# A change to a kernel

A Trainium2 kernel in raw Bass. Each change is traced through the code before it is run; then its result is given, and at the end why.

## The inputs

From the reference program:

~~~python
kernel_name = 'mk_sandwich_d4_jaxref_r8_2a1848'
~~~

The reference program's inputs, by name, type and shape:

~~~text
L0_attn_x: float32 [16, 256, 128]
L0_attn_v_first: float32 [8, 64, 128]
L0_attn_ln_pre_w: float32 [128]
L0_attn_ln_pre_b: float32 [128]
L0_attn_ln_attn_w: float32 [128]
L0_attn_ln_attn_b: float32 [128]
L0_attn_ln_ffn_w: float32 [128]
L0_attn_ln_ffn_b: float32 [128]
L0_attn_x_r: float32 [128]
L0_attn_x_w: float32 [128]
L0_attn_x_k: float32 [128]
L0_attn_x_v: float32 [128]
L0_attn_x_a: float32 [128]
L0_attn_x_g: float32 [128]
L0_attn_w0: float32 [128]
L0_attn_w1: float32 [128, 64]
L0_attn_w2: float32 [64, 128]
L0_attn_a0: float32 [128]
L0_attn_a1: float32 [128, 64]
L0_attn_a2: float32 [64, 128]
L0_attn_g1: float32 [128, 128]
L0_attn_g2: float32 [128, 128]
L0_attn_k_k: float32 [128]
L0_attn_k_a: float32 [128]
L0_attn_r_k: float32 [16, 8]
L0_attn_W_r: float32 [128, 128]
L0_attn_W_k: float32 [128, 128]
L0_attn_W_v: float32 [128, 128]
L0_attn_W_o: float32 [128, 128]
L0_attn_gn_w: float32 [128]
L0_attn_gn_b: float32 [128]
L0_attn_ffn_x_k: float32 [128]
L0_attn_W_ffn1: float32 [128, 512]
L0_attn_W_ffn2: float32 [512, 128]
L0_ffn_shared_w1: float32 [512, 128]
L0_ffn_shared_b1: float32 [512]
L0_ffn_shared_w2: float32 [128, 512]
L0_ffn_shared_b2: float32 [128]
L0_ffn_router_w: float32 [8, 128]
L0_ffn_router_b: float32 [8]
L0_ffn_spec_w1: float32 [8, 512, 128]
L0_ffn_spec_b1: float32 [8, 512]
L0_ffn_spec_w2: float32 [8, 128, 512]
L0_ffn_spec_b2: float32 [8, 128]
L1_attn_Wqkvg: float32 [512, 128]
L1_attn_bqkvg: float32 [512]
L1_attn_wave_frequency: float32 [16]
L1_attn_wave_damping: float32 [16]
L1_attn_wave_phase: float32 [16]
L1_attn_field_coupling: float32 [16, 16]
L1_attn_Wout: float32 [128, 128]
L1_attn_bout: float32 [128]
L1_ffn_wqkv: float32 [2, 128, 1536]
L1_ffn_q_scale: float32 [2, 64]
L1_ffn_k_scale: float32 [2, 64]
L1_ffn_wo: float32 [2, 512, 128]
L1_ffn_ln_g: float32 [2, 128]
L1_ffn_ln_b: float32 [2, 128]
L1_ffn_w1: float32 [2, 128, 682]
L1_ffn_b1: float32 [2, 682]
L1_ffn_w2: float32 [2, 341, 128]
L1_ffn_b2: float32 [2, 128]
L2_attn_W_in: float32 [128, 2320]
L2_attn_conv_w: float32 [256, 4]
L2_attn_conv_b: float32 [256]
L2_attn_delta_param: float32 [16]
L2_attn_W_gate: float32 [128, 256]
L2_attn_norm_w: float32 [256]
L2_attn_W_out: float32 [256, 128]
L2_ffn_gate_w: float32 [8, 128]
L2_ffn_w1: float32 [512, 8, 128]
L2_ffn_b1: float32 [8, 512]
L2_ffn_w2: float32 [128, 8, 512]
L2_ffn_b2: float32 [8, 128]
L3_attn_norm_scale: float32 [128]
L3_attn_w_in: float32 [128, 644]
L3_attn_conv_weight: float32 [4, 256]
L3_attn_conv_bias: float32 [256]
L3_attn_A_log: float32 [4]
L3_attn_dt_bias: float32 [4]
L3_attn_w_out: float32 [256, 128]
L3_ffn_ln1_weight: float32 [128]
L3_ffn_ln1_bias: float32 [128]
L3_ffn_ln2_weight: float32 [128]
L3_ffn_ln2_bias: float32 [128]
L3_ffn_qkv_weight: float32 [192, 128]
L3_ffn_proj_weight: float32 [128, 128]
L3_ffn_router_weight: float32 [128, 8]
L3_ffn_moe_w1: float32 [8, 128, 256]
L3_ffn_moe_w2: float32 [8, 256, 128]
~~~

## The kernel

This version passes the check below. Parts that the changes do not touch are left out, as marked.

~~~python
from contextlib import ExitStack
import numpy as np
import concourse.bass as bass
from concourse import mybir
F32 = mybir.dt.float32
BF16 = mybir.dt.bfloat16
ALU = mybir.AluOpType
ACT = mybir.ActivationFunctionType
AX = mybir.AxisListType
SEQS, SEQ, C = 16, 256, 128
P = 128
TILES = SEQS * SEQ // P
PAIRS = SEQS // 2
PT = 4
PN = PT * P
EPS = 1e-5
BIG = 1e30
class Core:
    def __init__(self, nc, ctx, dram):
        self.nc, self.ctx, self.dram = nc, ctx, dram
# ... lines 21 to 32 left out
        self.bank = [ctx.enter_context(nc.psum_tensor(f"bank{i}", [P, 512], F32)) for i in range(8)]
    def norm_buffers(self, name, rows, ctx=None):
        return [self.sb(f"{name}_parts", [P, rows, 6], ctx=ctx), self.sb(f"{name}_moments", [P, rows, 2], ctx=ctx),
                self.sb(f"{name}_rstd", [P, rows], ctx=ctx), self.sb(f"{name}_shifted", [P, rows], ctx=ctx)]
    def sb(self, name, shape, dtype=F32, ctx=None):
        return (ctx or self.ctx).enter_context(self.nc.sbuf_tensor(name, shape, dtype))
    def sem(self, name):
        handle = self.nc.alloc_semaphore(name)
        self.semaphores.append(handle)
        return handle
# ... lines 43 to 46 left out
class Norm:
    def __init__(self, core, name, rows, eps, buffers):
        self.core, self.rows, self.eps = core, rows, eps
        self.parts, self.moments, self.rstd, self.shifted = buffers
        self.moments_ready = core.sem(f"{name}_moments_ready")
        self.rstd_ready = core.sem(f"{name}_rstd_ready")
    def find_moments(self, dve, row_of):
        for r in range(self.rows):
            dve.bn_stats(self.parts[:, r, :], row_of(r))
        dve.drain()
        for r in range(self.rows):
            last = dve.bn_aggr(self.moments[:, r, :], self.parts[:, r, :])
# ... lines 59 to 73 left out
    def __init__(self, core, name, keep_rows, turned, last=False, bank=7):
        self.core, self.keep_rows, self.turned, self.last = core, keep_rows, turned, last
# ... lines 76 to 94 left out
        last = dve.tensor_tensor(x, x, core.branch[:], ALU.add)
# ... lines 96 to 132 left out
    nc, dram = core.nc, core.dram
# ... lines 134 to 179 left out
def top_two(core, name, ctx, logits, weights, normalised, act_exp):
# ... lines 181 to 187 left out
    def wide(small):
        return small[:].unsqueeze(2).broadcast_to(shape)
    ranks = order[:].unsqueeze(1).broadcast_to(shape)
    def run(dve):
# ... lines 192 to 194 left out
        for k in range(2):
# ... lines 196 to 208 left out
            if k == 0:
                dve.tensor_copy(picked[:], work[:])
                dve.scalar_tensor_tensor(rest[:], work[:], -BIG, logits[:], ALU.mult, ALU.add)
# ... lines 212 to 228 left out
def moe_block(core, name, tail, shared, bias, normalised, chunks, capacity=None, source_t=None, base=None):
    nc, dram = core.nc, core.dram
    heads = EXPERTS + (1 if shared else 0)
# ... lines 232 to 234 left out
    with ExitStack() as ctx:
# ... lines 236 to 242 left out
        if bias:
# ... lines 244 to 249 left out
        if capacity:
            earlier = core.sb(f"{name}_earlier", [P, P], ctx=ctx)
            ones = core.sb(f"{name}_ones", [P, P], ctx=ctx)
# ... lines 253 to 257 left out
        weights_in = core.sem(f"{name}_weights_in")
# ... lines 259 to 263 left out
        if bias:
# ... lines 265 to 269 left out
        loads = 3 + (2 if bias else 0) + (1 if shared else 0) + (2 if capacity else 0)
# ... lines 271 to 276 left out
        def slot_turn(i, e):
            back = 1 if heads % 2 and e == 0 else 2
            if isinstance(i, int) and i * heads + e < back:
# ... lines 280 to 282 left out
        def _(sp):
# ... lines 284 to 286 left out
            if bias:
# ... lines 288 to 291 left out
            if capacity:
                sp.dma_start(earlier[:], dram["earlier"]).then_inc(weights_in, 16)
                sp.dma_start(ones[:], dram["ones"]).then_inc(weights_in, 16)
        @block.tensor
        def _(pe):
            pe.wait_ge(weights_in, 16 * loads)
# ... lines 298 to 310 left out
            if capacity:
# ... lines 312 to 314 left out
                pe.matmul(hbank[1][:, 0:TILES * EXPERTS], ones[:], flat, start=True,
# ... lines 316 to 318 left out
            def pair(i, has_tail):
                def up(e):
                    for f in range(chunks):
                        n = e * chunks + f
                        if not (isinstance(i, int) and n < 4):
# ... lines 324 to 336 left out
                for e in range(1, heads + 1):
                    if e < heads:
                        up(e)
                    if e == 2 and bias:
# ... lines 341 to 346 left out
                    if e == 1 and bias:
# ... lines 348 to 361 left out
        def _(act):
            act.wait_ge(weights_in, 16 * loads)
            with act.Fori(0, PAIRS // 2) as m:
                for k in range(2):
                    act.wait_ge(logit_rows_up, m * 2 + k + 1)
                    act.wait_ge(logits_up, m * 2)
                    act.activation(logit_rows[:, k, :], rbank[k][0:EXPERTS, :], ACT.Identity,
                                   bias=router_b[:, 0:1] if shared else 0.0).then_inc(logit_rows_down, 1)
            act.wait_ge(exp_asked, 1)
            act.activation(weights[:], weights[:], ACT.Exp).then_inc(exp_done, 1)
            def pair(i, has_tail):
                for e in range(heads):
                    if (turn := slot_turn(i, e)) is not None:
                        act.wait_ge(out_up, turn)
                    for f in range(chunks):
                        n = e * chunks + f
                        act.wait_ge(hidden_up, i * per_pair + n + 1)
                        act.activation(hid[:, e % 2, f, :], hbank[n % 4][:], ACT.Gelu_apprx_tanh,
                                       bias=b1[:, n:n + 1] if bias else 0.0).then_inc(hidden_done, 1)
                    if e == 1 and bias:
# ... lines 382 to 396 left out
        def _(dve):
# ... lines 398 to 405 left out
            if capacity:
                dve.sem_inc(picks_ready, 1)
                dve.wait_ge(weights_in, 16 * loads)
# ... lines 409 to 412 left out
                for e in range(EXPERTS):
                    dve.tensor_tensor_scan(before[:, 1:TILES, e], ones[:, 0:TILES - 1], counts[:, 0:TILES - 1, e], 0.0,
# ... lines 415 to 424 left out
            if bias and shared:
                dve.memset(pair_weights[:], 1.0)
                dve.drain()
            def stage(i):
                if not (isinstance(i, int) and i == 0):
# ... lines 430 to 432 left out
            def pair(i, has_next):
                if bias:
# ... lines 435 to 452 left out
                if bias and has_next:
                    stage(i + 1)
                tail.dve(dve, i)
            if bias:
# ... lines 457 to 460 left out
class TurnedNorm:
    def __init__(self, core, name, ctx, bank, eps=None):
        self.core, self.bank = core, bank
        self.norm = Norm(core, name, PT, core.eps if eps is None else eps, core.norm_buffers(name, PT, ctx))
        self.rows = core.sb(f"{name}_rows", [P, PT, C], ctx=ctx)
# ... lines 466 to 481 left out
    def act(self, act, i, out, scale, shift):
        act.wait_ge(self.turned, i + 1)
        return act.activation(out, self.bank[:], ACT.Identity, bias=shift, scale=scale).then_inc(self.taken, 1)
def attention_over_sequences(core):
    nc, dram = core.nc, core.dram
    HEADS, GROUPS, HD = 16, 4, 8
    PER = HEADS // GROUPS
    GW = (PER + 2) * HD
    LAGS = SEQS
    SCALE = float(1.0 / np.sqrt(HD).astype(np.float32))
    with ExitStack() as ctx:
        qkv = core.sb("attn_qkv", [P, TILES, GROUPS * GW], ctx=ctx)
        scores = core.sb("attn_scores", [P, TILES * HEADS, LAGS], ctx=ctx)
# ... lines 495 to 503 left out
        weights_in = core.sem("attn_weights_in")
# ... lines 505 to 558 left out
        with ExitStack() as inner:
# ... lines 560 to 565 left out
            by_head = scores[:].rearrange("p (t h) l -> p t h l", h=HEADS)
# ... lines 567 to 572 left out
            def score_product(eng, n, lag, g):
# ... lines 574 to 576 left out
                return eng.tensor_tensor(product(n, count), queries, keys.broadcast_to([P, count, PER, HD]), ALU.mult)
            def value_product(eng, n, lag, g):
# ... lines 579 to 581 left out
                return eng.tensor_tensor(product(n, count), share_of.broadcast_to([P, count, PER, HD]),
                                         values.broadcast_to([P, count, PER, HD]), ALU.mult)
# ... lines 584 to 598 left out
            def _(act):
                act.wait_ge(exp_asked, 1)
                act.activation(scores[:], scores[:], ACT.Exp).then_inc(exp_done, 1)
            @block.vector
            def _(dve):
                dve.memset(scores[:], -BIG)
# ... lines 605 to 619 left out
                dve.tensor_reduce(top[:], scores[:], AX.X, ALU.max)
                dve.drain()
                dve.tensor_tensor(scores[:], scores[:],
                                  top[:].unsqueeze(2).broadcast_to([P, TILES * HEADS, LAGS]), ALU.subtract)
                dve.drain()
                dve.tensor_scalar(scores[:], scores[:], SCALE, None, ALU.mult)
# ... lines 626 to 628 left out
                dve.tensor_reduce(top[:], scores[:], AX.X, ALU.add)
# ... lines 630 to 648 left out
        with ExitStack() as inner:
# ... lines 650 to 656 left out
            def _(dve):
                share_rows = share[:].rearrange("p (t h) -> p t h", h=HEADS)
                def scale(i):
                    dve.wait_ge(scaled_turned, i)
                    for t in range(PT):
                        last = dve.tensor_tensor(scaled[:, t, :].rearrange("p (h d) -> p h d", d=HD),
                                                 mixed[:, i * PT + t, :].rearrange("p (h d) -> p h d", d=HD),
                                                 share_rows[:, i * PT + t, :].unsqueeze(2).broadcast_to([P, HEADS, HD]),
                                                 ALU.mult)
                    last.then_inc(scaled_ready, 1)
                def pair(i, has_next):
# ... lines 668 to 674 left out
                    if has_next:
                        scale(i + 1)
                    ln2.dve_rows(dve, i, rows)
                scale(0)
# ... lines 679 to 721 left out
class Rms(Norm):
# ... lines 723 to 731 left out
    def scale(self, dve, turn, out_of, row_of):
# ... lines 733 to 736 left out
def ssm_block(core, name, tail, heads, mamba):
    nc, dram = core.nc, core.dram
    INNER, STATE, TAPS = 2 * C, 64, 4
# ... lines 740 to 743 left out
    units = 2 * heads
    SPAN = 3 * P
# ... lines 746 to 756 left out
    with ExitStack() as ctx:
        sb = lambda n, shape, dtype=F32: core.sb(f"{name}_{n}", shape, dtype, ctx=ctx)
        sem = lambda n: core.sem(f"{name}_{n}")
        wx, wdt = sb("wx", [P, INNER]), sb("wdt", [P, heads])
        wbc, wgate = sb("wbc", [P, bc_items, P if not mamba else STATE]), sb("wgate", [P, INNER])
# ... lines 762 to 768 stand in the diff
            x_rows = sb("x_rows", [P, PT, INNER])
            bc = sb("bc", [P, bc_items, PN])
        else:
            x_wide = sb("x_wide", [P, PT, CH, EACH * (P + HD)])
            b_rows, c_rows = sb("b_rows", [P, bc_items // 2, PN]), sb("c_rows", [P, 2, bc_items // 2, PN])
# ... lines 774 to 779 left out
        part16, parts = sb("part16", [heads, PN], BF16), sb("parts", [96, PN], BF16)
        decay, mixer = sb("decay", [P, 2, SPAN]), sb("mixer", [P, 2, SPAN])
# ... lines 782 to 785 left out
        if mamba:
            dt_rows, scores = sb("dt_rows", [P, PT, heads]), sb("scores", [P, SPAN])
# ... lines 788 to 795 left out
            rms_eps = sb("rms_eps", [P, 16])
            rms = Rms(core, f"{name}_rms", PT, rms_eps, core.norm_buffers(f"{name}_rms", PT, ctx))
        weights_in, ready = sem("weights_in"), sem("ready")
        up = sem("work_up")
        down = [sem("work_down_even"), sem("work_down_odd")]
        padded_ready, conv_ready, x_bent = sem("padded_ready"), sem("conv_ready"), sem("x_bent")
# ... lines 802 to 813 stand in the diff
                w, i = late_items.index((kind, n)), i + 1
                if not (isinstance(i, int) and i == PAIRS):
                    w += LATE_AT
            elif isinstance(i, int) and i == 0:
                w = first_items.index((kind, n))
# ... lines 819 to 821 left out
            return i * W - len(late_items) + w, w % 2, i * (W // 2) - 1 + w // 2
        def wait_up(eng, i, kind, n):
            eng.wait_ge(up, place(i, kind, n)[0] + 1)
        @block.sync
        def _(sp):
# ... lines 827 to 834 stand in the diff
            pool.memset(ones_dt[:], 1.0)
            pool.memset(parts[:], 0.0)
            pool.memset(padded[:], 0.0)
            if not mamba:
                pool.memset(x_wide[:], 0.0)
# ... lines 840 to 860 left out
        def _(pe):
            pe.wait_ge(weights_in, 16 * loads)
            pe.wait_ge(folded, 1)
            source = in_rows[:]
            def run_item(i, kind, n):
                _, side, before = place(i, kind, n)
                if not (isinstance(before, int) and before < 1):
# ... lines 868 to 923 left out
            def pair(i, has_late):
                def item(kind, n):
                    run_item(i, kind, n)
                def unit(u):
                    j, h = divmod(u, heads)
                    n = i * units + u
                    s = [j * SEQ, j * SEQ + P]
# ... lines 931 to 943 stand in the diff
                        b, c = bc[0:STATE, 0, :], bc[0:STATE, 1, :]
                        turn_no = i * 2 + j
                        skip = isinstance(i, int) and j < 1
                        need = turn_no
                        gb = gbank[0]
                    else:
                        b, c = b_rows[:, h // 2, :], c_rows[:, h % 2, h // 2, :]
                        skip = isinstance(i, int) and u < 2
                        need = n - 1
                        gb = gbank[u % 2]
                    if not skip:
                        pe.wait_ge(scores_taken, need)
                    pe.matmul(gb[:, 0:SEQ], b[:, s[0]:s[0] + P], c[:, s[0]:s[0] + SEQ], start=True, stop=True)
                    pe.matmul(gb[:, SEQ:SPAN], b[:, s[1]:s[1] + P], c[:, s[1]:s[1] + P], start=True,
                              stop=True).then_inc(scores_up, 1)
                def mix(u):
                    j, h = divmod(u, heads)
                    pe.wait_ge(mixer_done, i * units + u + 1)
                    if h == 0 and not (isinstance(i, int) and j == 0):
                        pe.wait_ge(y_taken, i * 2 + j)
                    m = mixer[:, u % 2, :]
                    if not mamba:
                        c, k = divmod(h, EACH)
                        x = [x_wide[:, 2 * j + t, c, k * P:(k + 1) * P] for t in range(2)]
                        pe.matmul(ybank[:, c * SEQ:(c + 1) * SEQ], x[0], m[:, 0:SEQ], start=(k == 0), stop=False)
                        pe.matmul(ybank[:, c * SEQ + P:(c + 1) * SEQ], x[1], m[:, SEQ:SPAN], start=False,
# ... lines 970 to 975 left out
                    pe.matmul(ybank[:, at[1]], m[:, SEQ:SPAN], x[1], start=False, stop=True).then_inc(y_up, 1)
                if not mamba:
                    pe.wait_ge(staged, i + 1)
                for w, (kind, n) in enumerate(first_items[:-1]):
                    if w == LATE_AT and has_late:
                        late_of(i - 1)
                    item(kind, n)
                pe.wait_ge(parts_ready, i + 1)
# ... lines 984 to 989 stand in the diff
                        unit(u + 1)
                    if u == heads + (0 if mamba else 3):
                        item("turn_y", 0)
                    mix(u)
                    if u == tail_at[3] and has_late and tail.turned:
# ... lines 995 to 1002 left out
        def _(act):
            act.wait_ge(weights_in, 16 * loads)
# ... lines 1005 to 1007 left out
            if mamba:
                act.activation(head_cols[:, 1:2], head_cols[:, 1:2], ACT.Exp).then_inc(soft_ready, 1)
            def pair(i, has_late):
# ... lines 1011 to 1016 left out
                if mamba:
                    bank, sign = take("turn_in", 0)
                    act.activation(in_t[:], bank[:], ACT.Identity, scale=cols[:, 0:1]).then_inc(sign, 1)
                for c in range(CH):
                    bank, sign = take("x", c)
                    act.wait_ge(conv_ready, i * CH)
                    ins = act.activation(padded[:, c, :, TAPS - 1:], bank[:].rearrange("p (j t) -> p j t", j=2),
                                         ACT.Identity)
                    ins.then_inc(sign, 1)
# ... lines 1026 to 1031 left out
                act.activation(bent[:], raw[:], ACT.Abs, bias=head_cols[:, 0:1])
# ... lines 1033 to 1035 left out
                act.activation(bent[:], bent[:], ACT.Exp, scale=-1.0)
                act.drain()
                act.activation(bent[:], bent[:], ACT.Ln, bias=1.0)
                act.drain()
                act.sem_inc(raw_ready, 1)
                for b in bc_order:
# ... lines 1042 to 1045 left out
                    if b == bc_order[0]:
                        act.wait_ge(scores_up, i * (2 if mamba else units))
# ... lines 1048 to 1058 left out
                    bank, sign = take("gate", g)
                    act.wait_ge(y_taken, 2 * i)
                    act.activation(gate[:].rearrange("p t c -> p (t c)")[:, g * PN:(g + 1) * PN], bank[:],
                                   ACT.Silu if mamba else ACT.Sigmoid).then_inc(sign, 1)
                for c in range(CH):
# ... lines 1064 to 1075 stand in the diff
                        turned_y(i, 0)
                    if u == tail_at[3] and has_late and tail.turned:
                        tail.act(act, i - 1)
                if not mamba:
                    square(i, 1)
# ... lines 1081 to 1109 left out
        def _(dve):
            if not mamba:
                dve.memset(c_rows[:], 0.0)
            dve.wait_ge(weights_in, 16 * loads)
# ... lines 1114 to 1122 left out
            def used(i):
                if not (isinstance(i, int) and i == 0):
                    wait_up(dve, i - 1, "turn_x", CH - 1)
            def take_gated(i, j):
                dve.wait_ge(y_up, i * units + (j + 1) * heads)
# ... lines 1128 to 1138 left out
            def take_out(i):
# ... lines 1140 to 1142 left out
                else:
                    rms.scale(dve, i, lambda r: core.branch[:, r, :], lambda r: core.branch[:, r, :])
                dve.drain()
            def pair(i, has_late):
                if mamba:
                    rms.find_moments(dve, lambda r: core.normed[:, i * PT + r, :])
                    used(i)
                    rms.scale(dve, i, lambda r: scaled[:, r, :],
# ... lines 1151 to 1157 left out
                for k in range(TAPS):
                    for c in range(CH):
                        tap = taps[:, c, k:k + 1]
                        shifted = padded[:, c, :, k:k + SEQ]
                        if k == 0:
                            ins = dve.tensor_scalar(conv[:, c], shifted, tap, taps[:, c, TAPS:TAPS + 1],
                                                    ALU.mult, ALU.add)
                        else:
                            ins = dve.scalar_tensor_tensor(conv[:, c], shifted, tap, conv[:, c], ALU.mult, ALU.add)
                        if k == TAPS - 1:
                            ins.then_inc(conv_ready, 1)
                    dve.drain()
                dve.wait_ge(raw_ready, i + 1)
                dve.wait_ge(y_up, i * units)
# ... lines 1172 to 1184 left out
                for part in range(3):
                    dve.tensor_copy(part16[:], cum[:])
                    dve.drain()
                    dve.tensor_copy(parts[32 * part:32 * part + heads, :], part16[:])
# ... lines 1189 to 1198 left out
                if not mamba:
                    dve.wait_ge(scores_up, i * units)
# ... lines 1201 to 1204 left out
                for c in range(CH):
# ... lines 1206 to 1210 left out
                    if mamba:
                        for t in range(PT):
                            each = heads // CH
                            ins = dve.tensor_tensor(out[:, t].rearrange("p (h d) -> p h d", d=HD),
                                                    bank[:, t].rearrange("p (h d) -> p h d", d=HD),
                                                    dt_rows[:, t, c * each:(c + 1) * each].unsqueeze(2).broadcast_to(
                                                        [P, each, HD]), ALU.mult)
                    else:
                        out = x_wide[:, :, c].rearrange("p t (h k) -> p t h k", k=P + HD)[:, :, :, 0:HD]
                        ins = dve.tensor_copy(out, bank.rearrange("p t (h d) -> p t h d", d=HD))
                    ins.then_inc(down[w], 1)
                for u in range(units):
                    j, h = divmod(u, heads)
                    n = i * units + u
                    if not mamba:
                        dve.wait_ge(scores_up, n + 1)
# ... lines 1227 to 1244 stand in the diff
                        if u == tail_at[0]:
                            take_out(i - 1)
                            tail.dve_branch(dve, i - 1)
                        elif u == tail_at[1]:
                            tail.dve_stream(dve, i - 1)
# ... lines 1250 to 1257 left out
def local_layer(core, layer, tail):
    nc, dram = core.nc, core.dram
    name = f"local{layer}"
    HEADS, HD = 8, 64
# ... lines 1262 to 1264 left out
    FC = -(-HID // P)
    HALF = C // 2
    WINDOWS = SEQ // 64
# ... lines 1268 to 1273 left out
    def live(s):
        return not isinstance(s, int) or 0 <= s < SEQS
    def frame_items(s):
        return [[item for item in slot if live(s + ahead_of[item])] for slot in frame_slots]
    def frame_base(s):
        if isinstance(s, int):
# ... lines 1280 to 1288 left out
    def occurs(kind, step):
        return not isinstance(step, int) or 0 <= step - pairs_back[kind] < PAIRS
    def items_at(items, step):
        return [kind for kind in items if occurs(kind, step)]
    def taken_before(items, step):
        if isinstance(step, int):
# ... lines 1295 to 1303 left out
    with ExitStack() as ctx:
        sb = lambda n, shape, dtype=F32: core.sb(f"{name}_{n}", shape, dtype, ctx=ctx)
        sem = lambda n: core.sem(f"{name}_{n}")
# ... lines 1307 to 1310 left out
        ident16, masks = sb("ident16", [P, P], BF16), sb("masks", [P, WINDOWS * P], BF16)
# ... lines 1312 to 1327 left out
        weights_in, tables_ready = sem("weights_in"), sem("tables_ready")
# ... lines 1329 to 1340 left out
        loads = 9
        block = ctx.enter_context(nc.Block())
        def wait_from(eng, semaphore, count):
            if not (isinstance(count, int) and count < 1):
# ... lines 1345 to 1369 left out
        def _(sp):
# ... lines 1371 to 1375 left out
            sp.dma_start(ident16[:], dram["identity16"]).then_inc(weights_in, 16)
            sp.dma_start(masks[:], dram["window"]).then_inc(weights_in, 16)
        @block.tensor
        def _(pe):
            pe.wait_ge(weights_in, 16 * loads)
            def item(s, j, what):
                n = a_number(s, what)
                of = s + ahead_of[what]
                bank = abank[(n if isinstance(n, int) else a_number(2, what)) % 2]
                at = (j + ahead_of[what]) % 2
                wait_from(pe, a_down, n - 1)
                if what[0] in "mv":
                    m = int(what[1])
                    t, part = (m, 2) if what[0] == "v" else divmod(m, 2)
# ... lines 1390 to 1392 left out
                else:
                    t, part = divmod(int(what[1]), 2)
# ... lines 1395 to 1399 left out
            def scores(i, u):
                j, c = divmod(u, CH)
# ... lines 1402 to 1406 left out
                pe.matmul(bank[:], ident16[:], masks[:], start=True, stop=False)
# ... lines 1408 to 1422 left out
            def mix(i, u):
                j, c = divmod(u, CH)
# ... lines 1425 to 1479 left out
            def slot(i, u, has_next):
                j, h = divmod(u, CH)
                items = frame_items(2 * i + j)[h]
                if has_next or u + 2 < UNITS:
                    scores(*ahead(i, u + 2))
                if not (isinstance(i, int) and i == 0 and u == 0):
# ... lines 1486 to 1498 left out
            scores(0, 0)
            scores(0, 1)
# ... lines 1501 to 1507 left out
        def _(act):
            act.wait_ge(weights_in, 16 * loads)
            act.wait_ge(tables_ready, 1)
            def take(s, j, what):
                n = a_number(s, what)
                bank = abank[(n if isinstance(n, int) else a_number(2, what)) % 2]
# ... lines 1514 to 1523 left out
                elif what[0] == "m":
                    m = int(what[1])
                    t, part = divmod(m, 2)
# ... lines 1527 to 1543 left out
            def probabilities(i, u):
# ... lines 1545 to 1547 left out
                for w in range(WINDOWS):
                    last = act.activation(probs[:, u % 2, w, :], sbank[u % 2][:, w * P:(w + 1) * P], ACT.Exp,
                                          bias=peak[:, u % 2, w:w + 1], accum_out=total[:, u % 2, w:w + 1])
# ... lines 1551 to 1554 left out
            def take_mixed(i, u):
                j, c = divmod(u, CH)
# ... lines 1557 to 1564 left out
            def late(step, u, point):
# ... lines 1566 to 1578 left out
                if kind == "turn_z":
                    act.activation(z_t[:], bank[:], ACT.Identity, bias=cols[:, 1:2],
                                   scale=cols[:, 0:1]).then_inc(down, 1)
# ... lines 1582 to 1584 left out
                else:
                    c = int(kind[1])
                    k = widths[c]
                    act.activation(bent[0:k, c, :], bank[0:k, :], ACT.Identity,
                                   bias=cols[0:k, 2 + FC + c:3 + FC + c]).then_inc(down, 1)
# ... lines 1590 to 1603 left out
            def slot(i, u, has_next):
                j, h = divmod(u, CH)
# ... lines 1606 to 1608 left out
                if not (isinstance(i, int) and i == 0 and u == 0):
# ... lines 1610 to 1630 left out
        def _(pool):
# ... lines 1632 to 1634 left out
            def other_half(s, j, m):
                t, part = divmod(m, 2)
# ... lines 1637 to 1639 left out
                pool.tensor_tensor(
                    turned_part[:, m % 2, :].rearrange("p (h s d) -> p h s d", s=2, d=HD // 2), rows,
                    sines.broadcast_to([P, HEADS, 2, HD // 2]), ALU.mult).then_inc(part_ready, 1)
            def scale(s, j, m):
# ... lines 1644 to 1646 left out
            def normalise(i, u):
                pool.wait_ge(share_ready, i * UNITS + u + 1)
                pool.tensor_tensor(probs[:, u % 2], probs[:, u % 2], total[:, u % 2, :].unsqueeze(2).broadcast_to(
# ... lines 1650 to 1661 left out
            def slot(i, u, has_next):
                j, h = divmod(u, CH)
                powers(i, u)
                products(2 * i + j, j, h)
                if live(2 * i + j + 2):
                    scale(2 * i + j + 2, j, h)
                if has_next or u + 1 < UNITS:
                    normalise(*ahead(i, u + 1))
            for s in range(FIRST, 0):
                for h in range(CH):
                    products(s, s % 2, h)
                    if live(s + 2):
                        scale(s + 2, s % 2, h)
# ... lines 1675 to 1678 left out
        def _(dve):
# ... lines 1680 to 1682 left out
            dve.wait_ge(weights_in, 16 * loads)
# ... lines 1684 to 1700 left out
            def rotate(s, j, m):
                t, part = divmod(m, 2)
# ... lines 1703 to 1705 left out
                dve.tensor_tensor(by_head, by_head, tables[:, part, t, 0, :].unsqueeze(1).broadcast_to(
# ... lines 1707 to 1711 left out
                dve.tensor_tensor(by_head, by_head, size[:, j, t, part, :].unsqueeze(2).broadcast_to(
# ... lines 1713 to 1787 left out
            def slot(i, u, has_next):
                j, h = divmod(u, CH)
# ... lines 1790 to 1804 left out
def wave_block(core, tail):
    nc, dram = core.nc, core.dram
    name = "wave"
    HEADS = 16
# ... lines 1809 to 1811 left out
    PI2 = float(np.float32(np.round((TWO_PI - PI1) * 2 ** 22) / 2 ** 22))
# ... lines 1813 to 1815 left out
    with ExitStack() as ctx:
        sb = lambda n, shape, dtype=F32: core.sb(f"{name}_{n}", shape, dtype, ctx=ctx)
        sem = lambda n: core.sem(f"{name}_{n}")
# ... lines 1819 to 1832 left out
        weights_in, params_in = sem("weights_in"), sem("params_in")
# ... lines 1834 to 1841 left out
        loads = 6
# ... lines 1843 to 1865 left out
        def _(act):
# ... lines 1867 to 1869 left out
            act.activation(stat[:, 0:1], stat[:, 0:1], ACT.Exp, scale=-1.0)
            act.drain()
            act.activation(stat[:, 0:1], stat[:, 0:1], ACT.Ln, bias=1.0).then_inc(exp_done, 1)
            act.wait_ge(exp_asked, 1)
            act.activation(fade[:], time[:], ACT.Exp, scale=stat[:, 1:2])
            act.activation(coupling[:], coupling[:], ACT.Exp)
            act.activation(turns[:], phase[:], ACT.Sin, scale=0.5)
            act.drain()
            act.sem_inc(exp_done, 1)
            act.wait_ge(weights_in, 16 * loads)
            with act.Fori(0, PAIRS) as i:
                for part in range(2):
                    act.wait_ge(up, i * 4 + part + 1)
                    act.wait_ge(taken, i * 4)
                    act.activation(ex[:, part, :], core.bank[part][:], ACT.Exp, bias=cols[:, part:part + 1])
# ... lines 1885 to 1887 left out
                act.activation(gate[:], core.bank[3][:], ACT.Sigmoid, bias=cols[:, 3:4])
# ... lines 1889 to 1912 left out
        def _(pe):
            pe.wait_ge(weights_in, 16 * loads)
# ... lines 1915 to 1970 left out
        def _(dve):
# ... lines 1972 to 2003 left out
            dve.tensor_copy(coupling_wide[:], coupling[:].unsqueeze(2).broadcast_to([HEADS, HEADS, HD])).then_inc(
# ... lines 2005 to 2011 left out
            dve.wait_ge(weights_in, 16 * loads)
# ... lines 2013 to 2066 left out
    nc, dram = core.nc, core.dram
# ... lines 2068 to 2080 left out
        sb = lambda n, shape, dtype=F32, c=ctx: core.sb(f"{name}_{n}", shape, dtype, ctx=c)
        sem = lambda n: core.sem(f"{name}_{n}")
        heads = sb("heads", [P, 3, P])
# ... lines 2084 to 2093 left out
def rwkv_arrays(core, sem, heads, heads_in, kept, arrays, GROUPS, HALF, DECAY):
    nc, dram = core.nc, core.dram
    name = "rwkv"
    with ExitStack() as inner:
# ... lines 2098 to 2100 left out
        rows, pre_rows = attn.rows, isb("pre_rows", [P, 2, C])
# ... lines 2102 to 2110 left out
        decay = [isb(f"decay{s}", [P, PN]) for s in range(2)]
# ... lines 2112 to 2119 left out
        weights_in = sem("weights_in")
# ... lines 2121 to 2169 left out
        def _(pe):
# ... lines 2171 to 2180 left out
            def pair(i, s, has_last=True, has_next=True):
                pe.wait_ge(mix_ready, i + 1)
                for w, kind in enumerate(items):
                    bank = core.bank[w % NB]
                    if not (isinstance(i, int) and i == 0 and w < NB):
# ... lines 2186 to 2219 left out
        def _(act):
# ... lines 2221 to 2226 left out
            def pair(i):
                s = i % 2
                r, w, k, v, b = sent[s]
                def take(kind, out, func, signal=None, rows=P, more=(), **args):
                    n = index[kind]
                    act.wait_ge(up, i * W + n + 1)
                    for other, its_func, its_scale in more:
                        act.activation(other, core.bank[n % NB][0:rows, :], its_func, scale=its_scale)
# ... lines 2235 to 2253 left out
                take("a2", b[:], ACT.Sigmoid, a_ready, bias=cols[:, 9:10])
                take("w2", decay[s][:], ACT.Sigmoid, bias=cols[:, 8:9])
# ... lines 2256 to 2259 left out
                act.activation(decay[s][:], decay[s][:], ACT.Exp, scale=-DECAY)
# ... lines 2261 to 2274 left out
                act.activation(lengths[:], lengths[:], ACT.Exp, scale=-0.5).then_inc(lengths_ready, 1)
# ... lines 2276 to 2289 left out
        def _(dve):
# ... lines 2291 to 2293 left out
            def normalise(i):
# ... lines 2295 to 2298 left out
                dve.tensor_tensor(rows[:], rows[:], pre_rows[:, 0, :].unsqueeze(1).broadcast_to([P, PT, C]), ALU.mult)
                dve.drain()
                dve.tensor_tensor(x1, rows[:], pre_rows[:, 1, :].unsqueeze(1).broadcast_to([P, PT, C]), ALU.add)
# ... lines 2302 to 2315 left out
            def products(q, s):
                r, w, k, v, b = sent[s]
                d = decay[s]
# ... lines 2319 to 2408 left out
def rwkv_scan(core, sem, arrays, mixed_out, out_sent, x_back, x_dram):
# ... lines 2410 to 2415 left out
    CK = 8
    BLOCKS = STEPS // CK
    OUT = 4
    with ExitStack() as inner:
# ... lines 2420 to 2434 left out
        def _(act):
            def stage(m):
# ... lines 2437 to 2443 left out
                def spread(out, array):
                    for h in range(PH):
                        act.activation(out[:, :, h * HD * HD:(h + 1) * HD * HD].rearrange("p c (i j) -> p c i j", j=HD),
                                       array[:, h * HD:(h + 1) * HD, :].rearrange("p j c -> p c j").unsqueeze(2)
                                       .broadcast_to([P, CK, HD, HD]), ACT.Identity)
# ... lines 2449 to 2472 left out
        def _(sp):
            for o in range(BLOCKS // OUT):
                sp.wait_ge(taken, (o + 1) * OUT)
                width = OUT * 2 * CK
                sp.dma_start(mixed_out.rearrange("b (g c) t -> (b g) c t", c=PC)[:, :, o * width:(o + 1) * width],
# ... lines 2478 to 2483 left out
        def _(pe):
            pe.wait_ge(cleared, 1)
            pe.matmul(state_bank[0][:, 0:ST], core.ident[:], nothing[:], start=True, stop=True).then_inc(state_ready, 1)
            def turn_out(m, j, slot):
                if j == 0:
                    pe.wait_ge(shown_ready, (m + 1) * CK)
                    if not (isinstance(m, int) and m < 2):
# ... lines 2491 to 2496 left out
            def steps(m, slot, has_last=True):
                for k in range(CK):
# ... lines 2499 to 2502 left out
                    if not (isinstance(c, int) and c == 0):
# ... lines 2504 to 2524 left out
        def _(pool):
            def add(c, slot, k):
# ... lines 2527 to 2530 left out
                if not (isinstance(c, int) and c < 2):
                    pool.wait_ge(state_ready, c)
                pool.tensor_tensor(out.rearrange("p (a i) j -> p a i j", i=HD),
                                   v.rearrange("p (a i) o -> p a i o", i=HD).broadcast_to(shape),
                                   key.broadcast_to(shape), ALU.mult).then_inc(added_ready, 1)
# ... lines 2536 to 2545 left out
        def _(dve):
            dve.memset(nothing[:], 0.0).then_inc(cleared, 1)
            def steps(m, slot):
                dve.wait_ge(staged, m + 1)
                for k in range(CK):
# ... lines 2551 to 2554 left out
                    dve.tensor_tensor(recalled[:, s], state.unsqueeze(1).broadcast_to([P, 3, ST]), to_sa[:, slot, k],
# ... lines 2556 to 2561 left out
                    for a in range(2):
                        dve.tensor_tensor(
                            removed[:, s, a].rearrange("p (h i j) -> p h i j", h=PH, j=HD),
                            sa[:, a].rearrange("p (h i) -> p h i", i=HD).unsqueeze(3).broadcast_to(shape),
                            rows_of[:, slot, k, a, :].rearrange("p (h j) -> p h j", j=HD).unsqueeze(2).broadcast_to(
                                shape), ALU.mult).then_inc(removed_ready, 1)
                    if k == 0 and not (isinstance(m, int) and m < 2):
                        dve.wait_ge(summed, m - 1)
                    now = dve.tensor_tensor(shown[:, slot, k], state.unsqueeze(1).broadcast_to([P, 2, ST]),
# ... lines 2571 to 2579 left out
def rwkv_out(core, tail, heads, kept, mixed_out, x_back):
    nc, dram = core.nc, core.dram
    name = "rwkv"
    HC = 4
    with ExitStack() as inner:
# ... lines 2585 to 2593 left out
        weights_in, own_in, gate_in = sem2(core, "weights_in"), sem2(core, "own_in"), sem2(core, "gate_in")
# ... lines 2595 to 2662 left out
        def _(act):
            act.wait_ge(weights_in, 64)
            def square(i):
# ... lines 2666 to 2668 left out
                act.activation(spread[:], core.bank[0][:], ACT.Ln, bias=cols[:, 4:5])
                act.drain()
                act.activation(spread[:], spread[:], ACT.Exp, scale=-0.5).then_inc(rooted, 1)
            def pair(i, has_tail, has_next=True):
# ... lines 2673 to 2680 left out
                for f in range(HC):
                    act.wait_ge(hidden_up, i * HC + f + 1)
                    act.activation(relu[:, f, :], core.bank[2 + f][:], ACT.Relu).then_inc(relu_done, 1)
# ... lines 2684 to 2777 left out
def build(nc, dram, out, blocks=("rwkv", "moe0", "wave", "local", "ssm", "moe2", "mamba", "attn3")):
    with ExitStack() as ctx:
# ... lines 2780 to 2786 left out
        if "moe0" in blocks:
            moe_block(core, "moe0", Tail(core, "moe0", keep_rows=False, turned=True), shared=True, bias=True,
# ... lines 2789 to 2801 left out
        if "moe2" in blocks:
            moe_block(core, "moe2", Tail(core, "moe2", keep_rows=True, turned=False), shared=False, bias=True,
# ... lines 2804 to 2808 left out
        if "attn3" in blocks:
            attention_over_sequences(core)
            core.end_of_block()
            moe_block(core, "moe3", Tail(core, "moe3", keep_rows=False, turned=False, last=True), shared=False,
                      bias=False, normalised=True, chunks=2, capacity=capacity, base=core.normed)
# ... lines 2814 to 2820 left out
def arrange(inputs):
# ... lines 2822 to 2824 left out
    out = {
        "identity": np.eye(P, dtype=np.float32),
        "earlier": (t[:, None] < t[None, :]).astype(np.float32),
        "ones": np.ones((P, P), np.float32),
# ... lines 2829 to 2846 left out
    def columns(*names):
        return np.stack([a[n].reshape(-1) for n in names], axis=1)
# ... lines 2849 to 2851 left out
    def ssm(name, w_in, wx, wbc, wgate, wdt, w_out, taps, conv_b, heads, cols, head_cols):
# ... lines 2853 to 2855 left out
        out[f"{name}_wout"] = w_out.reshape(inner // P, P, C).transpose(1, 0, 2)
        out[f"{name}_taps"] = np.concatenate([taps, conv_b[:, None]], axis=1).reshape(inner // P, P, 5).transpose(1, 0, 2)
        out[f"{name}_cols"], out[f"{name}_head_cols"] = cols, head_cols
        row = np.arange(96)
        mine = ((row % 32)[:, None] == np.arange(heads)[None, :])
# ... lines 2861 to 2867 stand in the diff
        np.stack([a["L2_attn_delta_param"]] * 2, axis=1))
    w_in, ns = a["L3_attn_w_in"], a["L3_attn_norm_scale"]
    ssm("mamba", w_in, slice(256, 512), w_in[:, 516:644].reshape(P, 2, 64), w_in[:, 0:256], slice(512, 516),
        a["L3_attn_w_out"], a["L3_attn_conv_weight"].T, a["L3_attn_conv_bias"], 4, np.stack([ns, ns], axis=1),
        np.stack([a["L3_attn_dt_bias"], a["L3_attn_A_log"]], axis=1))
    hd, f32 = 64, np.float32
# ... lines 2874 to 2876 left out
    freqs = np.concatenate([freqs, freqs], axis=1)
    base = (half + f32(0.4 * hd)) / f32(1.4 * hd)
    scale = base[None, :] ** ((pos - SEQ // 2) / f32(32.0))[:, None]
    scale = np.concatenate([scale, scale], axis=1)
    sign = np.where(np.arange(hd) < hd // 2, f32(-1.0), f32(1.0))
    tabs = np.stack([np.stack([np.cos(freqs) * scale * f32(8.0), np.sin(freqs) * sign * scale * f32(8.0)]),
                     np.stack([np.cos(freqs) / scale, np.sin(freqs) * sign / scale])])
    out["rotary"] = tabs.reshape(2, 2, 2, P, hd).transpose(3, 0, 2, 1, 4).astype(f32)
# ... lines 2885 to 2888 left out
    gap = np.concatenate(gaps, axis=1)
    out["window"] = np.where((gap >= 0) & (gap <= 64), 0.0, -BIG).astype(bf16)
    hid = a["L1_ffn_w2"].shape[1]
    fc = -(-hid // P)
    def padded(v):
        return np.concatenate([v, np.zeros((*v.shape[:-1], fc * P - hid), v.dtype)], axis=-1)
    for l in range(2):
# ... lines 2896 to 2898 left out
        both = np.stack([padded(w1[:, :hid]), padded(w1[:, hid:])])
        out[f"local{l}_w1"] = both.reshape(2, C, fc, P).transpose(1, 2, 0, 3)
        out[f"local{l}_w2"] = padded(a["L1_ffn_w2"][l].T).reshape(C, fc, P).transpose(2, 1, 0)
        out[f"local{l}_cols"] = np.concatenate(
            [a["L1_ffn_ln_g"][l][:, None], a["L1_ffn_ln_b"][l][:, None], padded(b1[:hid]).reshape(fc, P).T,
             padded(b1[hid:]).reshape(fc, P).T, a["L1_ffn_b2"][l][:, None]], axis=1)
        own = np.stack([a["L1_ffn_q_scale"][l], a["L1_ffn_k_scale"][l]])
        other = np.concatenate([own[:, hd // 2:], own[:, :hd // 2]], axis=1)
        out[f"local{l}_scales"] = np.stack([own, other], axis=1).reshape(-1)
    out["wave_params"] = np.stack([a["L1_attn_wave_frequency"], a["L1_attn_wave_damping"],
                                   a["L1_attn_wave_phase"], a["L1_attn_wave_phase"]], axis=1)
    out["wave_time"] = np.broadcast_to(pos[None], (16, SEQ))
# ... lines 2911 to 2915 left out
    out["wave_spread"] = (np.arange(16)[:, None] == head[None, :]).astype(f32)
    out["wave_same"] = (channel[:, None] == channel[None, :]).astype(f32)
# ... lines 2918 to 2921 left out
    out["rwkv_wide"] = np.stack([L("W_r"), L("W_k"), L("W_v"), L("g1"), L("g2")], axis=1)
    out["rwkv_low"] = np.stack([L("w1"), L("a1")], axis=1)
    out["rwkv_high"] = np.stack([L("w2"), L("a2")], axis=1)
    same_head = (head[:, None] == head[None, :]).astype(f32)
    out["rwkv_heads"] = np.stack([same_head, np.where(same_head > 0, L("r_k").reshape(-1)[:, None], f32(0.0)),
                                  np.where(same_head > 0, f32(0.125), f32(0.0))], axis=1)
    out["rwkv_out_cols"] = np.concatenate(
        [columns("L0_attn_ln_ffn_w", "L0_attn_ln_ffn_b", "L0_attn_ffn_x_k", "L0_attn_gn_w"), np.full((C, 1), 0.00064, f32)],
        axis=1)
# ... lines 2931 to 2939 left out
    arrays, dram = {}, {}
    for name, array in arrange(inputs).items():
        arrays[f"in_{name}_dram"] = array
        dram[name] = nc.dram_tensor(f"in_{name}_dram", array.shape, mybir.dt.from_np(array.dtype),
                                    kind="ExternalInput").ap()
# ... lines 2945 to 2948 left out
~~~

## The check

Each version is built for the chip and then run in the instruction-level simulator with its race detector on. The run must end, and the outputs must be finite and agree with the reference within bounds. A version can fail by a data race, a semaphore race, a deadlock, NaN or inf, wrong values, a read of memory that it has not written, or a refusal by the build. The simulator fills memory that was never written with NaN and refuses most reads of bytes that still belong to an earlier tile.

## Change 1, to the kernel above

~~~diff
--- before.py
+++ after.py
@@ -762,7 +762,7 @@
         wout, taps, cols = sb("wout", [P, CH, C]), sb("taps", [P, CH, TAPS + 1]), sb("cols", [P, CH])
         head_cols = sb("head_cols", [heads, 2])
         pick, unpick = sb("pick", [96, heads, P], BF16), sb("unpick", [96, heads], BF16)
-        ident16, future = sb("ident16", [P, P], BF16), sb("future", [P, P], BF16)
+        causal, shifts = sb("causal", [P, 3, P]), sb("shifts", [P, PT, heads])
         padded = sb("padded", [P, CH, 2, SEQ + TAPS - 1])
         conv = sb("conv", [P, CH, 2, SEQ])
         if mamba:
@@ -802,12 +802,13 @@
         raw_ready, soft_ready, parts_ready = sem("raw_ready"), sem("soft_ready"), sem("parts_ready")
         delta_ready = sem("delta_ready")
         decay_up, decay_done = sem("decay_up"), sem("decay_done")
+        shifts_up, shifts_taken = sem("shifts_up"), sem("shifts_taken")
         scores_up, scores_taken = sem("scores_up"), sem("scores_taken")
         mixer_done, y_up, y_taken = sem("mixer_done"), sem("y_up"), sem("y_taken")
         out_stored = sem("out_stored")
         gated_ready, folded, squared = sem("gated_ready"), sem("folded"), sem("squared")
         dbank, gbank, ybank, work = core.bank[0:2], core.bank[2:4], core.bank[4], core.bank[5:7]
-        loads = 12
+        loads = 11
         block = ctx.enter_context(nc.Block())
         def place(i, kind, n):
             if (kind, n) in late_items:
@@ -827,8 +828,7 @@
             for to, what in ((wx, "wx"), (wdt, "wdt"), (wbc, "wbc"), (wgate, "wgate"), (wout, "wout"), (taps, "taps"),
                              (cols, "cols"), (head_cols, "head_cols"), (pick, "pick"), (unpick, "unpick"),):
                 sp.dma_start(to[:], dram[f"{name}_{what}"]).then_inc(weights_in, 16)
-            sp.dma_start(ident16[:], dram["identity16"]).then_inc(weights_in, 16)
-            sp.dma_start(future[:], dram["future"]).then_inc(weights_in, 16)
+            sp.dma_start(causal[:], dram["causal"]).then_inc(weights_in, 16)
         @block.gpsimd
         def _(pool):
             pool.memset(rms_eps[:], 1e-6 if mamba else 1.1920928955078125e-07)
@@ -931,13 +931,10 @@
                     bank = dbank[u % 2]
                     if not (isinstance(i, int) and u < 2):
                         pe.wait_ge(decay_done, n - 1)
-                    for col, rows, width in ((0, s[0], SEQ), (SEQ, s[1], P)):
-                        pe.matmul(bank[:, col:col + width], pick[:, h, :], parts[:, rows:rows + width],
-                                  start=True, stop=False)
-                        pe.matmul(bank[:, col:col + width], parts[:, rows:rows + P],
-                                  unpick[:, h:h + 1].broadcast_to([96, width]), start=False, stop=False)
-                        last = pe.matmul(bank[:, col:col + P], ident16[:], future[:], start=False, stop=True)
-                    last.then_inc(decay_up, 1)
+                    if u == 1:
+                        pe.wait_ge(shifts_taken, i + 1)
+                    pe.matmul(bank[:, 0:SEQ], pick[:, h, :], parts[:, s[0]:s[0] + SEQ], start=True,
+                              stop=True).then_inc(decay_up, 1)
                     if mamba and h:
                         return
                     if mamba:
@@ -984,6 +981,12 @@
                 for kind, n in first_items[-3:-1]:
                     _, side, before = place(i, kind, n)
                     pe.wait_ge(down[side], before + 1)
+                if not (isinstance(i, int) and i == 0):
+                    pe.wait_ge(decay_done, i * units)
+                for t in range(PT):
+                    last = pe.matmul(dbank[1][:, t * heads:(t + 1) * heads], parts[:, t * P:(t + 1) * P], unpick[:],
+                                     start=True, stop=True)
+                last.then_inc(shifts_up, 1)
                 unit(0)
                 for u in range(units):
                     if u + 1 < units:
@@ -1064,12 +1067,20 @@
                     act.wait_ge(conv_ready, i * CH + c + 1)
                     flat = conv[:, c].rearrange("p j t -> p (j t)")
                     act.activation(flat, flat, ACT.Silu).then_inc(x_bent, 1)
+                act.wait_ge(shifts_up, i + 1)
+                act.activation(shifts[:].rearrange("p t h -> p (t h)"), dbank[1][:, 0:PT * heads], ACT.Identity)
+                act.drain()
+                act.sem_inc(shifts_taken, 1)
                 for u in range(units):
                     n = i * units + u
+                    j, h = divmod(u, heads)
                     act.wait_ge(decay_up, n + 1)
                     if not (isinstance(i, int) and u < 2):
                         act.wait_ge(mixer_done, n - 1)
-                    act.activation(decay[:, u % 2, :], dbank[u % 2][:, 0:SPAN], ACT.Exp).then_inc(decay_done, 1)
+                    act.activation(decay[:, u % 2, 0:SEQ], dbank[u % 2][:, 0:SEQ], ACT.Exp,
+                                   bias=shifts[:, 2 * j, h:h + 1])
+                    act.activation(decay[:, u % 2, SEQ:SPAN], dbank[u % 2][:, P:SEQ], ACT.Exp,
+                                   bias=shifts[:, 2 * j + 1, h:h + 1]).then_inc(decay_done, 1)
                     if u == heads + 1 and not mamba:
                         square(i, 0)
                     if u == heads + (1 if mamba else 4):
@@ -1227,18 +1238,21 @@
                         scored = gbank[u % 2][:, 0:SPAN]
                     elif h == 0:
                         dve.wait_ge(scores_up, i * 2 + j + 1)
-                        dve.tensor_copy(scores[:], gbank[0][:, 0:SPAN]).then_inc(scores_taken, 1)
+                        dve.tensor_tensor(scores[:], gbank[0][:, 0:SPAN], causal[:].rearrange("p k t -> p (k t)"),
+                                          ALU.mult).then_inc(scores_taken, 1)
                         dve.drain()
                     if mamba:
                         scored = scores[:]
                     dve.wait_ge(decay_done, n + 1)
                     if u >= 2:
                         dve.wait_ge(y_up, n - 1)
-                    ins = dve.tensor_tensor(mixer[:, u % 2, :], decay[:, u % 2, :], scored, ALU.mult)
-                    ins.then_inc(mixer_done, 1)
+                    ins = dve.scalar_tensor_tensor(mixer[:, u % 2, :], decay[:, u % 2, :], 1.0, scored, ALU.min, ALU.mult)
                     if not mamba:
                         dve.drain()
                         dve.sem_inc(scores_taken, 1)
+                        on_time = mixer[:, u % 2, :].rearrange("p (k t) -> p k t", t=P)[:, 0::2, :]
+                        ins = dve.tensor_tensor(on_time, on_time, causal[:, 0::2, :], ALU.mult)
+                    ins.then_inc(mixer_done, 1)
                     if u == heads - 1:
                         take_gated(i, 0)
                     if has_late:
@@ -2861,7 +2875,8 @@
         out[f"{name}_pick"] = np.broadcast_to(mine[:, :, None], (96, heads, P)).astype(bf16)
         out[f"{name}_unpick"] = (-mine.astype(np.float32)).astype(bf16)
     out["identity16"] = np.eye(P, dtype=bf16)
-    out["future"] = np.where(t[:, None] <= t[None, :], 0.0, -BIG).astype(bf16)
+    on_time = (t[:, None] <= t[None, :]).astype(np.float32)
+    out["causal"] = np.stack([on_time, np.ones((P, P), np.float32), on_time], axis=1)
     w_in, nw = a["L2_attn_W_in"], a["L2_attn_norm_w"]
     ssm("ssm", w_in, slice(0, 256), w_in[:, 256:2304].reshape(P, 16, P), a["L2_attn_W_gate"], slice(2304, 2320),
         a["L2_attn_W_out"], a["L2_attn_conv_w"], a["L2_attn_conv_b"], 16, nw.reshape(2, P).T,
~~~

### Trace

1. The diff, hunk by hunk.
- Tiles: `ident16` and `future` (256 B each per partition) go. `causal` [P,3,P] F32 (1536 B) and `shifts` [P,PT,heads] F32 (256 B at 16 heads, 64 B at 4) arrive.
- Semaphores `shifts_up` and `shifts_taken` are added; `loads` goes from 12 to 11.
- SP: one `causal` load replaces two loads.
- PE `unit`: six matmuls into `dbank[u % 2]` become one, [P,256]; at `u == 1` there is a wait on `shifts_taken`.
- PE `pair`: a guarded wait on `decay_done`, then four matmuls into `dbank[1]`, then `shifts_up`.
- ACT: `dbank[1]` is copied to `shifts`; the Exp is split in two, each with a bias column.
- DVE: `causal` multiplies, a clamp with `ALU.min`, and `mixer_done` moved.
- Host: `future` becomes `causal`.

2. Loads. The SP loop names ten items (wx, wdt, wbc, wgate, wout, taps, cols, head_cols, pick, unpick). Ten plus `causal` is 11, which equals `loads`, so `weights_in` reaches 176 and each `16 * loads` wait means that all have landed. `identity16` stays in the host dictionary for the local layer. The printed uses of `future` are removed together.

3. Space. Growth is 1792 − 512 = 1280 B for the ssm block and 1088 B for mamba. Some tiles are left out, so no total can be formed; the growth is small.

4. Does the new algebra give the same exponent? Before, the bank held cum[t] − cum[s], plus −BIG where s > t. Now `pick[:, h, :]` against `parts[:, s[0]:s[0] + SEQ]` gives cum[t] on every partition for 256 columns. The lhsT `parts[:, t*P:(t+1)*P]` [96,128] with `unpick[:]` [96,heads] gives [128,heads] holding −cum[s]. For j=1, s[0]=256 and s[1]=384, so the source tiles are t=2 and t=3, which are `2 * j` and `2 * j + 1`. The second Exp reads `dbank[u % 2][:, P:SEQ]`, which is t in 128..255 of the sequence, and writes columns 256:384, the s[1] block. The layout is preserved.

5. Are the operands legal? Both sides of the new matmuls are bf16; the outputs are fp32 in one bank. The four groups write columns 0:16, 16:32, 32:48 and 48:64 (0:4 to 12:16 for mamba). Each is one matmul with `start=True`; the Trainium skill's PSUM page says that this clears written-bits over the bank but not data, so earlier columns keep their values. The bias `shifts[:, 2 * j, h:h + 1]` is a [128,1] SBUF operand. The DVE operations have at most one PSUM input.

6. `dbank[1]` at the start of a pair. For i=0 no decay has used it and the guard skips. For i=1, units=32: the last odd unit of pair 0 is number 31, read by ACT's thirty-second decay pair. `pe.wait_ge(decay_done, 32)` waits for it. The increment sits on the second Exp; the first is ahead on ACT's strict FIFO, so both reads are covered. Mamba has units=8, so the same wait is for 8.

7. `dbank[1]` within a pair. ACT waits `shifts_up >= i + 1`, copies, drains, then `act.sem_inc(shifts_taken, 1)`. Could unit 1 overwrite the bank while ACT still copies? `if u == 1: pe.wait_ge(shifts_taken, i + 1)` stands before its matmul. Unit 0 writes `dbank[0]`, a different bank. A middle unit, n=5, waits `decay_done >= 4`, so units 0 to 3 are read out, including 3, which held the same bank. The last unit, 31, waits for 30, covering unit 29.

8. `parts` is ready for the shift matmuls because `pe.wait_ge(parts_ready, i + 1)` comes earlier on PE. Can DVE rewrite `parts` for the next pair too soon? It first waits `y_up >= i * units`; those increments come from mixes later on PE than the shift matmuls. Closed.

9. Can the extra handshake hang? PE signals `shifts_up` before `unit(0)`, with nothing that depends on this pair's shifts in front of it. ACT reaches that wait at the place where it formerly waited for `decay_up` of unit 0, after the same Silu work. PE then blocks at `unit(1)` only until ACT's copy, whose one new requirement is already met. For i=1 the added `decay_done` wait needs pair 0's last decays, which need `mixer_done` for earlier units, and PE has issued all pair-0 units by then. No cycle. Each new semaphore has one producing engine.

10. `shifts` as scalar: the drain stands between its write and the first Exp. Its rewrite in the next pair follows `shifts_up`, which PE gives only after all old decays complete. Both Exps write `decay` after the `mixer_done >= n - 1` wait, so the old half-buffer has been consumed.

11. DVE, mamba: at h==0 `scores` becomes gbank times `causal`, followed by a drain; `scores_taken` is on that read. Each unit then computes min(decay, 1) times `scores`, and `ins.then_inc(mixer_done, 1)` is on that operation. `causal` has blocks on_time, ones, on_time: the diagonal for s0, full for the later half, the diagonal for s1. Matches the three 128-column blocks.

12. DVE, ssm: the clamp-and-multiply reads PSUM; a drain follows, then `scores_taken`. The in-place multiply covers `0::2`, blocks 0 and 2, after the drain. Is `mixer_done` too early now? It is attached to the in-place multiply, the last writer, and block 1 was written before the drain. PE's mix therefore sees the finished mixer. For u>=2 the `y_up >= n - 1` wait still protects the buffer.

13. What is in the masked region? With the −BIG term removed, s > t gives exp of a positive sum of up to 127 steps. If the steps are near 0.7 this approaches 88, where fp32 Exp goes to inf. The decay law and inputs are left out, so the size is undecided. An inf meets `1.0, scored, ALU.min, ALU.mult`: min(inf, 1) is 1, times a finite score, and the causal zero yields 0. In mamba the score is already 0, so 1·0 = 0. No inf·0 product arises, hence no NaN reaches `mixer`. An inf could stand in `decay` alone; the stated check asks for finite outputs, and no printed line shows whether an intermediate inf is refused.

14. Does the clamp alter wanted values? If cum does not increase, entries with s <= t have exp at most 1, apart from rounding on the diagonal. The three bf16 parts are the same for both terms, so the values agree to fp32 rounding. The decay's sign is set in left-out lines; the original mask and the name fit a falling cum.

15. Weighing. Bank reuse, handshakes, layout, masks and load counts all close. The riskiest new access is the shift matmuls in `dbank[1]`, closed on one side by `pe.wait_ge(decay_done, i * units)` and on the other by `pe.wait_ge(shifts_taken, i + 1)`. The remaining doubt is an inf in `decay` in the masked half, which the clamp stops before it spreads. A pass is forecast, with E the main alternative.

Verdict before the run: it passes the check (chance of passing: 68 in 100).

### Result

The version produced NaN or inf.

~~~text
NonfiniteError: dt.float32@bank1_set:[[512, 128], [1, 256]]_acted has 33 nonfinite elements, 0.1007080078125%
~~~

## Trying a fix

Step 13 found this. `bank1` is `dbank[1]`, `[1, 256]` is the first Exp's `0:SEQ` read, and `_acted` with 33 nonfinite elements names its result, which is refused before the DVE clamp. The repair must bound the exponent at zero before either Exp.

~~~diff
--- before.py
+++ after.py
@@ -1069,5 +1069,6 @@
                     act.activation(flat, flat, ACT.Silu).then_inc(x_bent, 1)
                 act.wait_ge(shifts_up, i + 1)
-                act.activation(shifts[:].rearrange("p t h -> p (t h)"), dbank[1][:, 0:PT * heads], ACT.Identity)
+                act.activation(shifts[:].rearrange("p t h -> p (t h)"), dbank[1][:, 0:PT * heads], ACT.Identity,
+                               scale=-1.0)
                 act.drain()
                 act.sem_inc(shifts_taken, 1)
@@ -1078,8 +1079,10 @@
                     if not (isinstance(i, int) and u < 2):
                         act.wait_ge(mixer_done, n - 1)
-                    act.activation(decay[:, u % 2, 0:SEQ], dbank[u % 2][:, 0:SEQ], ACT.Exp,
-                                   bias=shifts[:, 2 * j, h:h + 1])
-                    act.activation(decay[:, u % 2, SEQ:SPAN], dbank[u % 2][:, P:SEQ], ACT.Exp,
-                                   bias=shifts[:, 2 * j + 1, h:h + 1]).then_inc(decay_done, 1)
+                    act.activation(decay[:, u % 2, 0:SEQ], dbank[u % 2][:, 0:SEQ], ACT.Relu,
+                                   bias=shifts[:, 2 * j, h:h + 1], scale=-1.0)
+                    act.activation(decay[:, u % 2, SEQ:SPAN], dbank[u % 2][:, P:SEQ], ACT.Relu,
+                                   bias=shifts[:, 2 * j + 1, h:h + 1], scale=-1.0)
+                    act.drain()
+                    act.activation(decay[:, u % 2, :], decay[:, u % 2, :], ACT.Exp, scale=-1.0).then_inc(decay_done, 1)
                     if u == heads + 1 and not mamba:
                         square(i, 0)
~~~

With `shifts` negated, Relu gives max(cum[s] - cum[t], 0), and Exp with scale -1 is then at most 1 in both blocks. Wanted entries keep their exponent if cum falls, and `causal` still zeroes the rest. The drain orders the Relus before the in-place Exp, so `decay_done` covers the bank reads too. No tile or semaphore is added. A value error that the stop hid remains possible, but less likely than a pass. Chance of passing: 88 in 100.

The patched version passed the check.

The run confirms that no inf now stops the check and that the outputs agree; the patched version was not run on a chip. The patch cures the fault: its exponent is never above zero. It gives up the one-step Exp with bias, for two Relus, a drain and an Exp per unit. `ALU.min` is left redundant. Adding the −BIG matmuls back to the 256-column bank would not serve: columns `P:SEQ` are read both as the unmasked middle block with `s[0]` and as the diagonal block with `s[1]`. The mask would need the third block of the bank again, which takes back part of the change.

## Why change 1 failed

The deciding rule comes from the check and the message: an inf in an activation's own result fails, even where later steps would remove it. Before the change, `ident16` times `future` added −BIG inside the bank, so entries with s > t had a hugely negative exponent when Exp read them. By the code's arithmetic a chip would likely keep right values (not run).

The trace in hindsight. Step 13 reached the right place and left it open. It wrote that "no printed line shows whether an intermediate inf is refused", yet the check lists "NaN or inf" among the ways to fail, beside its demand that the outputs be finite. The forecast rested on inf being harmless once clamped, which answers whether `mixer` is right, not whether the check passes.

Its own numbers were also not finished: 127 × 0.7 is 88.9, already above the fp32 limit of about 88.7. The printed ACT lines with `ACT.Abs`, `scale=-1.0` and `ACT.Ln, bias=1.0` suggest a softplus, about 0.69 at a zero input and larger above it. Sums at that limit were likely within reach, though the decay's own factor is in left-out lines. The added `ALU.min` with 1.0 itself hinted at exponents above zero.

Step 15 named this doubt but ranked the pass above it. Steps 4, 6, 7 and 9, on the layout, the bank and the handshake, hold on recount.

To carry over. When a change moves a mask from before an Exp to after it, bound the exponent on the masked entries over the longest span. A later clamp or zero does not help if the check refuses inf at the Exp itself.
